# A change to a kernel

A Trainium2 kernel in raw Bass. Each change is traced through the code before it is run; then its result is given, and at the end why.

## The inputs

From the reference program:

~~~python
kernel_name = 'mk_early_fusion_d1_tok_img1024_r4_9fe0ab'
~~~

The reference program's inputs, by name, type and shape:

~~~text
x: float32 [64, 3, 224, 224]
txt: float32 [64, 32, 256]
L0_tok_W_embed: float32 [768, 256]
L0_tok_b_embed: float32 [256]
L0_tok_pos_embed: float32 [1, 196, 256]
L0_attn_Wq: float32 [256, 256]
L0_attn_Wk: float32 [256, 256]
L0_attn_Wv: float32 [256, 256]
L0_attn_Wo: float32 [256, 256]
L0_attn_bo: float32 [256]
L0_ffn_w_up: float32 [1024, 256]
L0_ffn_w_down: float32 [256, 1024]
~~~

## The kernel

This version passes the check below. Parts that the changes do not touch are left out, as marked.

~~~python
from contextlib import ExitStack
import numpy as np
import concourse.bass as bass
from concourse import mybir
ALU = mybir.AluOpType
ACT = mybir.ActivationFunctionType
AX = mybir.AxisListType
F32 = mybir.dt.float32
F32R = mybir.dt.float32r
F16 = mybir.dt.float16
BF16 = mybir.dt.bfloat16
B, C, SIDE, PATCH = 64, 3, 224, 16
NS = SIDE // PATCH
NPATCH = NS * NS
TXT = 32
S = NPATCH + TXT
R = S // 2
RP1 = NPATCH - R
D, H, HD, FF = 256, 16, 16, 1024
NPAIR = B // 2
T2 = 2 * S
TP = 2 * NPATCH
PROWS = 2 * C * NS
PCOLS = PATCH * SIDE
NFF = FF // 128
# ... lines 26 to 28 left out
ROUNDS = 6
# ... lines 30 to 33 left out
EPS = 1e-5
RMS_EPS = 1e-8
NEG = -1e30
DENSE = [("o", 0), ("o", 1), ("v", 0), ("pix", 0), ("pix", 1), ("pix", 2), ("pix", 3), ("pix", 4),
         ("emb", 0), ("pix", 5), ("x2t", 0), ("spare", 0), ("x2t", 1), ("up", 0), ("up", 1), ("up", 2), ("up", 3),
         ("up", 4), ("up", 5), ("up", 6), ("up", 7), ("mt", 0), ("emb", 1), ("ht", 0), ("ht", 1), ("v", 1),
         ("dn", 0), ("ss", 0), ("dn", 1), ("xt", 0), ("xt", 1), ("qk", 0), ("qk", 1), ("qk", 2), ("qk", 3), ("mt", 1)]
PER = {"pix": 6, "emb": 2, "up": 8, "o": 2, "ht": 2, "xt": 2, "qk": 4, "v": 2, "ss": 1,
       "dn": 2, "x2t": 2, "mt": 2}
LAG = {"pix": 0, "emb": 0, "ht": 0, "xt": 0, "qk": 0, "v": 1, "o": 3, "x2t": 3, "up": 3,
       "ss": 3, "dn": 3, "mt": 1}
# ... lines 45 to 52 stand in the diff
def build(nc, x, txt, w_embed, b_embed, pos, wqkvo, bo, w_upT, w_downT, out):
    with ExitStack() as ctx:
        def sb(name, shape, dt):
            return ctx.enter_context(nc.sbuf_tensor(name, shape, dt))
        def sem(name):
            return ctx.enter_context(nc.semaphore(name))
        ident = sb("ident", [128, 128], F32)
        idm = sb("idm", [128, R + 96], BF16)
        cmask = sb("cmask", [128, R + 96], BF16)
        onesb = sb("onesb", [128, 2], BF16)
# ... lines 63 to 66 left out
        wup = sb("wup", [128, 2, FF], BF16)
        wdn = sb("wdn", [128, NFF, D], BF16)
# ... lines 69 to 77 left out
        exps = sb("exps", [R, 2, 4], F32)
        aT = [sb("aT_hi", [128, 2, T2], F32R), sb("aT_lo", [128, 2, T2], F32R)]
        ct = [sb("ct_hi", [128, 2, T2], F32R), sb("ct_lo", [128, 2, T2], F32R)]
        qm = sb("qm", [128, 2, 2, 2, T2], F32)
        km = sb("km", [128, 2, 2, 2, T2], F32)
# ... lines 83 to 92 left out
        raw = cxraw[:, 2 * T2:4 * T2].rearrange("p (k y s) -> p k y s", k=2, y=2)
        xn = sb("xn", [R, 4 * D], F32)
        st2 = sb("st2", [R, 4, 6], F32)
        mv2 = sb("mv2", [R, 4, 2], F32)
        nb1 = sb("nb1", [R, 4], F32)
        nb2 = sb("nb2", [R, 4], F32)
        ve2 = sb("ve2", [R, 2, 4], F32)
        pw2 = sb("pw2", [R, 2, 4], F32)
        rm2 = sb("rm2", [R, 3, 4], F32)
        sc2 = sb("sc2", [R, 4], F32)
        xT2 = [sb("xT2_hi", [128, 2, T2], F16), sb("xT2_lo", [128, 2, T2], F16)]
        g = sb("g", [128, NFF, T2], F32)
        gl = sb("gl", [128, NFF, T2], F16)
        sq = sb("sq", [128, 4, T2], F32)
        acc = sb("acc", [128, T2], F32)
        accl = sb("accl", [128, T2], F16)
        ssq = sb("ssq", [R, 4, 4], F32)
# ... lines 110 to 120 left out
        dense = ctx.enter_context(nc.psum_tensor("dense", [128, 3, 512], F32))
        score = ctx.enter_context(nc.psum_tensor("score", [128, 4, 512], F32))
        pvps = ctx.enter_context(nc.psum_tensor("pvps", [128, 512], F32))
        s_we, s_wa, s_wt, s_row, s_txt = [sem(f"s_{z}") for z in ("we", "wa", "wt", "row", "txt")]
        s_pix = [sem(f"s_pix{i}") for i in range(2)]
        s_out = sem("s_out")
# ... lines 127 to 138 left out
        def count(per, pair, k):
            return (min(pair, NPAIR - 1) if isinstance(pair, int) else pair) * per + k
        def apart(eng):
            eng.sem_inc(s_apart, 1)
# ... lines 143 to 145 left out
        def live(pair):
            return not isinstance(pair, int) or 0 <= pair < NPAIR
# ... lines 148 to 174 left out
        def bank_of(name, k, pair=0):
            if pair == P and name in SPARE_BANK:
                return score[:, SPARE_BANK[name] + k]
            return dense[:, DENSE.index((name, k)) % 3]
        def hi_view(ap2d):
            return ap2d.bitcast(BF16)[:, 1::2]
        def col(blk, b):
            return b * S + blk * R
        last_pair = [km[0:R, P % 2].rearrange("p a b w -> p (a b) w"), sq[0:R]]
        def probs(pair, q):
# ... lines 185 to 190 stand in the diff
        block = ctx.enter_context(nc.Block())
        @block.sync
        def _(sp):
            xp = x.rearrange("b c (n q) w -> (b c n) (q w)", q=PATCH)
            def load_pixels(pair, ph):
                half = slice(ph * PCOLS // 2, (ph + 1) * PCOLS // 2)
                sp.dma_start(pixel_halves[ph], xp[bass.ds(pair * PROWS, PROWS), half]).then_inc(s_pix[ph], 16)
            load_pixels(0, 0)
            sp.dma_start(stage_e, w_embed).then_inc(s_we, 16)
            load_pixels(0, 1)
            sp.dma_start(posb[:], pos).then_inc(s_row, 16)
            sp.dma_start(brow, b_embed).then_inc(s_row, 16)
            sp.dma_start(stage_a, wqkvo).then_inc(s_wa, 16)
            sp.dma_start(borow[:], bo).then_inc(s_row, 16)
# ... lines 205 to 212 stand in the diff
                                     "p (b d) -> p b d", b=2)).then_inc(s_out, 16)
            def repack(pair, k):
                b, c = divmod(k, 2)
                sp.wait_ge(a["raw"], count(4, pair, k + 1))
                apart(sp)
                if k >= 2:
                    sp.wait_ge(v["cx"], count(4, pair, k - 1))
                    apart(sp)
                elif began(pair - 1):
                    sp.wait_ge(v["ct"], count(2, pair - 1, 2))
                    apart(sp)
                for y in range(2):
                    half = slice(64 * y, 64 * y + 64)
                    sp.dma_start(rs[half, k % 2], raw[1:128:2, k % 2, y]).then_inc(s_cx[k % 2], 16)
                    sp.dma_start(cx[half, c, b * S:b * S + S], raw[0:128:2, k % 2, y]).then_inc(s_cx[k % 2], 16)
            def step(t, hs):
                if live(t) and t + 1 < NPAIR:
                    sp.wait_ge(a["ro"], count(2, t, 1))
                    load_pixels(t + 1, 0)
                if live(t):
                    if isinstance(t, int) and t == 2:
                        sp.wait_ge(v["tern"], 2)
# ... lines 235 to 255 left out
        def _(eng):
            def mm(*args, **kw):
                return nc.tensor.matmul(*args, **kw)
            def three(ps, stat, mov, start, stop):
                mm(ps, stat[0], mov[0], start=start, stop=False)
                mm(ps, stat[1], mov[0], start=False, stop=False)
                return mm(ps, stat[0], mov[1], start=False, stop=stop)
            eng.wait_ge(p["w"], 7)
            def pixels(pair, k):
# ... lines 265 to 269 left out
                for i, n in enumerate(range(n0, n1)):
                    last = nc.tensor.transpose(ps[:, i * PROWS:(i + 1) * PROWS],
                                               patches[:, ph, n], ident[0:PROWS, 0:PROWS])
                last.then_inc(pe["pix"], 1)
            def embed(pair, m, ph):
# ... lines 275 to 280 left out
                for c in range(C):
                    mov = [q[:, ph].rearrange("p (b c n) -> p b c n", b=2, c=C)[:, :, c] for q in pT]
                    stat = [w[:, 2 * c + ph, m * 128:m * 128 + 128] for w in we]
                    last = three(o, stat, mov, ph == 0 and c == 0, ph == 1 and c == 2)
                if ph == 1:
                    last.then_inc(pe["emb"], 1)
            def hidden_rows(pair, blk):
# ... lines 288 to 292 left out
                for b in range(2):
                    for m in range(2):
                        c0 = b * NPATCH + blk * R
                        last = nc.tensor.transpose(ps[0:w, b * D + m * 128:b * D + m * 128 + 128],
                                                   hT[:, m, c0:c0 + w], ident[:])
                last.then_inc(pe["ht"], 1)
            def to_columns(pair, name, m, src):
                eng.wait_ge(*emptied(pair, name, m))
                ps = bank_of(name, m)
                for blk in range(2):
                    for b in range(2):
                        c0 = (2 * blk + b) * D + m * 128
                        last = nc.tensor.transpose(ps[:, col(blk, b):col(blk, b) + R], src[:, c0:c0 + 128],
                                                   ident[0:R, 0:R])
                last.then_inc(pe[name], 1)
            def queries_keys(pair, k):
# ... lines 309 to 319 left out
                for j in range(2):
                    for c in range(2):
                        if k == 0 and j == 0:
                            eng.wait_ge(v["xt"], count(2, pair, c + 1))
                        last = mm(ps[j], w_[j][c][0], aT[1][:, c], start=False, stop=(c == 1))
                    last.then_inc(pe["qk"], 1)
            def values(pair, k):
                eng.wait_ge(*emptied(pair, "v", k))
                b = 1 - k
                for blk in range(2):
                    for c in range(2):
                        last = three(bank_of("v", k)[0:R, blk * D:blk * D + D],
                                     [q[:, c, col(blk, b):col(blk, b) + R] for q in aT],
                                     [w[:, 2, c] for w in wa], c == 0, c == 1)
                last.then_inc(pe["v"], 1)
            def projection(pair, images=(0, 1)):
                for b in images:
                    eng.wait_ge(v["ct"], count(2, pair, b + 1))
                    for blk in range(2):
                        if b == 0:
                            eng.wait_ge(*emptied(pair, "o", blk))
                        for c in range(2):
# ... lines 342 to 348 stand in the diff
                ps = bank_of("up", m)
                if isinstance(pair, int) and pair == 0 and m == 0:
                    eng.wait_ge(v["tern"], 3)
                for i in range(2):
                    for c in range(2):
                        if m == 0:
                            eng.wait_ge((v if i else a)["x2t"], count(2, pair, c + 1))
                        last = mm(ps[:, 0:T2], wup[:, c, m * 128:m * 128 + 128], xT2[i][:, c],
                                  start=(c == 0 and i == 0), stop=(c == 1 and i == 1))
                last.then_inc(pe["up"], 1)
            def sum_squares(pair):
                eng.wait_ge(*emptied(pair, "ss", 0))
                ps = bank_of("ss", 0, pair)
                eng.wait_ge(v["accl"], count(1, pair, 1))
                for j in range(4):
                    c0 = col(j // 2, j % 2)
                    mm(ps[0:R, j:j + 1], hi_view(acc[:, c0:c0 + R]), onesb[:, 0:1], start=True, stop=False)
                    last = mm(ps[0:R, j:j + 1], accl[:, c0:c0 + R], onesb[:, 0:1], start=False, stop=True)
                last.then_inc(pe["ss"], 1)
            def down(pair, blk, part):
                if part == 0:
                    eng.wait_ge(*emptied(pair, "dn", blk))
                if blk == 0 and part < 2:
                    eng.wait_ge(v["gl"], count(8, pair, 4 * part + 4))
                b = part // 2
                c0 = col(blk, b)
                ps = bank_of("dn", blk, pair)[0:R, b * D:b * D + D]
                for m in range(4 * (part % 2), 4 * (part % 2) + 4):
                    mm(ps, hi_view(g[:, m, c0:c0 + R]), wdn[:, m], start=(m == 0), stop=False)
                    last = mm(ps, gl[:, m, c0:c0 + R], wdn[:, m], start=False, stop=(m == NFF - 1))
                if part == 3:
                    last.then_inc(pe["dn"], 1)
            def quad(i):
                return slice(32 * i, 32 * i + 32)
            def scores_columns(pair, q, emptied_by):
# ... lines 384 to 390 left out
                for r, kb, slot in COLUMNS[third]:
                    m, par = divmod(r, 2)
                    c0 = b * S + kb * R
                    for i in range(4):
                        last = mm(score[0:R, i, slot * R:(slot + 2 - kb) * R], km[quad(i), buf, m, par, c0:c0 + R],
# ... lines 396 to 398 left out
            def scores_rows(t, u, k):
# ... lines 400 to 405 left out
                for r, qb, slot in ROWS[third]:
                    m, par = divmod(r, 2)
                    c0 = b * S + qb * R
# ... lines 409 to 453 left out
            def step(t, hs):
                u = hs % 2
                A, Bm, Cc, Dd = live(t), live(t - 1), live(t - 2), live(t - 3)
                for k in range(ROUNDS):
# ... lines 458 to 494 left out
                    if Dd and k == 1:
                        eng.wait_ge(a["xn2"], count(4, t - 3, 4))
# ... lines 497 to 506 left out
                    if Dd and k == 4:
                        down(t - 3, 1, 2)
                        down(t - 3, 1, 3)
                    if A and k == 4:
                        eng.wait_ge(a["xn"], count(4, t, 4))
                        to_columns(t, "xt", 0, xn)
                        to_columns(t, "xt", 1, xn)
                    if A and k == 5:
# ... lines 515 to 520 stand in the diff
                projection(P)
                last_columns(2)
                weighted_values(L, 1)
                last_columns(3)
                weighted_values(L, 2)
                last_columns(4)
                last_columns(5)
                eng.wait_ge(a["xn2"], count(4, P, 4))
# ... lines 529 to 531 left out
                for m in range(2):
                    up(P, m)
                weighted_values(L, 5)
                for m in range(2, 8):
                    up(P, m)
                projection(L, (0,))
                down(P, 0, 0)
                down(P, 1, 0)
                projection(L, (1,))
# ... lines 541 to 559 stand in the diff
        def _(eng):
            act = nc.scalar.activation
            def reorder(pair, ph):
                eng.wait_ge(s_pix[ph], count(16, pair, 16))
                if ph == 0:
                    if began(pair - 4):
                        eng.wait_ge(pe["dn"], count(2, pair - 4, 2))
                    if began(pair - 1):
                        eng.wait_ge(pe["pix"], count(6, pair - 1, 6))
                act(patches[:, ph].rearrange("p n (q w) -> p q n w", q=8),
                    pixel_halves[ph].rearrange("p (q n w) -> p q n w", q=8, n=NS),
                    ACT.Copy).then_inc(a["ro"], 1)
            def pixels_hi(pair, k):
# ... lines 573 to 579 left out
                act(dst, src, ACT.Copy).then_inc(a["pix"], 1)
            def hi_part(name, m, dst, pair):
                eng.wait_ge(pe[name], count(2, pair, m + 1))
                act(dst[:, m], bank_of(name, m)[:, 0:T2], ACT.Copy).then_inc(a[name], 1)
            def exponential(pair, q):
# ... lines 585 to 599 left out
                act(probs(pair, q), score[0:R, :, 0:4 * R], ACT.Exp,
                    scale=float(HD) ** -0.5).then_inc(a["exp"], 1)
            def gelu(pair, m):
                eng.wait_ge(pe["up"], count(8, pair, m + 1))
                if m == 0:
                    if began(pair - 1):
                        eng.wait_ge(pe["dn"], count(2, pair - 1, 2))
                act(g[:, m], bank_of("up", m)[:, 0:T2], ACT.Gelu).then_inc(a["gelu"], 1)
            def square(pair, m):
                eng.wait_ge(a["gelu"], count(8, pair, m + 1))
                if m >= 4:
                    eng.wait_ge(p["acc"], count(7, pair, max(1, m - 4)))
                elif m == 0 and began(pair - 1):
                    eng.wait_ge(p["acc"], count(7, pair - 1, 7))
                act(sq[:, m % 4], g[:, m], ACT.Square).then_inc(a["sq"], 1)
            def queries(pair, u, m):
# ... lines 616 to 618 left out
                for par in range(2):
                    act(qm[:, par, u, m], bank_of("qk", 2 * m)[:, 0:T2], ACT.Copy,
                        scale=pmask[:, par:par + 1]).then_inc(a["q"], 1)
# ... lines 622 to 634 left out
            def normalized(src, dst, scale, bias, s_out_, s_bias, pair):
                eng.wait_ge(s_bias, count(1, pair, 1))
                for j in range(4):
                    act(dst[:, j * D:j * D + D], src[:, j * D:j * D + D], ACT.Identity,
                        bias=bias[:, j:j + 1], scale=scale[:, j:j + 1]).then_inc(s_out_, 1)
# ... lines 640 to 663 left out
            def step(t, hs):
# ... lines 665 to 667 left out
                for k in range(ROUNDS):
# ... lines 669 to 718 left out
                    if Dd and k == 1:
                        if began(t - 4):
                            eng.wait_ge(pe["up"], count(8, t - 4, 8))
                        hi_part("x2t", 0, xT2[0], t - 3)
                        hi_part("x2t", 1, xT2[0], t - 3)
                    if Dd and k == 2:
                        square(t - 3, 4)
                        square(t - 3, 5)
                    if Cc and k == 3:
                        context_hi(t - 2, 0)
                    if Cc and k == 5:
                        context_hi(t - 2, 1)
                    if A and k == 5:
                        queries(t, u, 1)
# ... lines 733 to 738 stand in the diff
                exponential(L, 3)
                unscaled(L, 1)
                exponential(L, 4)
                eng.wait_ge(pe["x2t"], count(2, P - 1, 2))
                normalized(h[0:R, P % 4], xn, sc2[:], nb2, a["xn2"], v["nb2"], P)
                exponential(L, 5)
                context_hi(L, 0)
                eng.wait_ge(pe["up"], count(8, P - 1, 8))
# ... lines 747 to 749 left out
                gelu(P, 0)
                gelu(P, 1)
                unscaled(L, 3)
                for m in range(2, 8):
                    gelu(P, m)
                context_hi(L, 1)
                eng.wait_ge(pe["pv"], count(4, L, 3))
# ... lines 757 to 774 stand in the diff
        def _(eng):
            tt, ts = nc.vector.tensor_tensor, nc.vector.tensor_scalar
            eng.memset(onesb[:], 1.0)
            for i, e in enumerate((-0.5, 0.5)):
                eng.memset(exps[:, i], e)
# ... lines 780 to 784 left out
            nc.vector.tensor_reduce(tmpm[:], ident[:].rearrange("p (i y d) -> p y i d", i=4, y=2), AX.X,
                                    ALU.add).then_inc(v["ones"], 1)
            nc.vector.tensor_reduce(fold, ident[:].rearrange("p (i c) -> p c i", i=4), AX.X,
                                    ALU.add).then_inc(v["ones"], 1)
            nc.vector.tensor_reduce(spare[:], ident[:, 0:128:16].rearrange("p (i y) -> p y i", y=2), AX.X,
                                    ALU.add).then_inc(v["ones"], 1)
# ... lines 791 to 793 left out
            ts(minus[:], spare[:], -1.0, None, ALU.mult).then_inc(v["ones"], 1)
# ... lines 795 to 828 left out
            def pixels_lo(pair, k):
                n0, n1 = NXG[k % 3]
                eng.wait_ge(a["pix"], count(6, pair, k + 1))
                src = bank_of("pix", k)[:, 0:(n1 - n0) * PROWS].rearrange("p (n r) -> p r n", r=PROWS)
                hi, lo = [q[:, k // 3].rearrange("p (r n) -> p r n", n=NS)[:, :, n0:n1] for q in
                          (pT[0][:].bitcast(F32), pT[1])]
                tt(lo, src, hi, ALU.subtract).then_inc(v["pix"], 1)
            def lo_part(name, m, hi, lo, pair):
                eng.wait_ge(a[name], count(2, pair, m + 1))
                tt(lo[:, m], bank_of(name, m)[:, 0:T2], hi[:, m], ALU.subtract).then_inc(v[name], 1)
# ... lines 839 to 849 left out
            def gelu_lo(pair, m):
                eng.wait_ge(a["gelu"], count(8, pair, m + 1))
                if m == 0 and began(pair - 1):
                    eng.wait_ge(pe["dn"], count(2, pair - 1, 2))
                tt(gl[:, m], g[:, m], hi_view(g[:, m]), ALU.subtract).then_inc(v["gl"], 1)
# ... lines 855 to 884 left out
            def maxima_in_queries(pair, buf, b):
                eng.wait_ge(pe["mt"], count(2, pair, b + 1))
                for par in range(2):
                    w = qm[:, par, buf, :, b * S:b * S + S]
                    last = nc.vector.scalar_tensor_tensor(
                        out=w, in0=bank_of("mt", b)[:, 0:T2].rearrange("p (m s) -> p m s", m=2),
                        scalar=spare[:, 1 - par:2 - par], in1=w, op0=ALU.mult, op1=ALU.add)
                last.then_inc(v["mq"], 1)
# ... lines 893 to 912 left out
            def scale_of(pair):
                eng.wait_ge(p["pw2"], count(1, pair, 1))
                tt(rm2[:, 0], pw2[:, 0], pw2[:, 1], ALU.mult).then_inc(v["rm2"], 1)
                eng.wait_ge(v["rm2"], count(3, pair, 1))
                ts(rm2[:, 1], rm2[:, 0], RMS_EPS, None, ALU.add).then_inc(v["rm2"], 1)
                eng.wait_ge(v["rm2"], count(3, pair, 2))
                nc.vector.reciprocal(rm2[:, 2], rm2[:, 1]).then_inc(v["rm2"], 1)
                eng.wait_ge(v["rm2"], count(3, pair, 3))
                if began(pair - 1):
                    eng.wait_ge(a["xn2"], count(4, pair - 1, 4))
                tt(sc2[:], pw2[:, 0], rm2[:, 2], ALU.mult).then_inc(v["sc2"], 1)
                eng.wait_ge(v["sc2"], count(1, pair, 1))
                bias_of(mv2, sc2[:], nb2, v["nb2"])
            def rms_of(pair):
                eng.wait_ge(p["ss"], count(1, pair, 1))
                ts(ssq[:, 3], ssq[:, 1], RMS_EPS, None, ALU.add).then_inc(v["rms"], 1)
                eng.wait_ge(v["rms"], count(2, pair, 1))
                nc.vector.reciprocal(ssq[:, 2], ssq[:, 3]).then_inc(v["rms"], 1)
                eng.wait_ge(v["rms"], count(2, pair, 2))
            def final(pair, hs, blk):
                eng.wait_ge(pe["dn"], count(2, pair, blk + 1))
                if blk == 0:
                    rms_of(pair)
                for b in range(2):
                    w = slice((2 * blk + b) * D, (2 * blk + b + 1) * D)
                    last = nc.vector.scalar_tensor_tensor(
                        out=h[0:R, hs, w], in0=bank_of("dn", blk, pair)[0:R, b * D:b * D + D],
                        scalar=ssq[:, 2, 2 * blk + b:2 * blk + b + 1], in1=h[0:R, hs, w],
                        op0=ALU.mult, op1=ALU.add)
                last.then_inc(v["fin"], 1)
            def step(t, hs):
                u = hs % 2
                A, Bm, Cc, Dd = live(t), live(t - 1), live(t - 2), live(t - 3)
                for k in range(ROUNDS):
                    if Bm and k == 1:
# ... lines 948 to 954 stand in the diff
                        lo_part("x2t", 0, xT2[0], xT2[1], t - 3)
                        lo_part("x2t", 1, xT2[0], xT2[1], t - 3)
                    if A and k == 4:
                        eng.wait_ge(p["rstd1"], count(1, t, 1))
                        if began(t - 1):
                            eng.wait_ge(a["xn"], count(4, t - 1, 4))
# ... lines 961 to 984 left out
                    if Dd and k == 0:
                        second_moments(t - 3)
                    if A and k == 0:
                        pixels_lo(t, 0)
                        pixels_lo(t, 1)
                        pixels_lo(t, 2)
                    if t == 0 and k == 0:
                        embedding_weights()
# ... lines 993 to 1008 stand in the diff
                        eng.wait_ge(v["h"], count(2, t, 2))
                        eng.wait_ge(s_txt, count(16, t, 16))
                        if began(t - 1):
                            eng.wait_ge(v["nb"], count(1, t - 1, 1))
# ... lines 1013 to 1016 left out
                        ts(ve1[:], mv1[:, :, 1:2].rearrange("p j o -> p (j o)"), EPS, None,
                           ALU.add).then_inc(v["ve1"], 1)
# ... lines 1019 to 1035 left out
            def second_moments(pair):
                residual(pair, pair % 4, 0)
                residual(pair, pair % 4, 1)
                eng.wait_ge(v["h2"], count(2, pair, 2))
                if began(pair - 1):
                    eng.wait_ge(v["nb2"], count(1, pair - 1, 1))
                moments(h[0:R, pair % 4], st2, mv2, v["st2"], v["mv2"], pair)
                eng.wait_ge(v["mv2"], count(4, pair, 4))
                if began(pair - 1):
                    eng.wait_ge(p["pw2"], count(1, pair - 1, 1))
                var = mv2[:, :, 1:2].rearrange("p j o -> p (j o)")
                ts(ve2[:, 0], var, EPS, None, ALU.add)
                nc.vector.tensor_copy(ve2[:, 1], var).then_inc(v["ve2"], 1)
            def low_sums(pair, sums=7):
                eng.wait_ge(p["acc"], count(7, pair, sums))
                if began(pair - 1):
                    eng.wait_ge(pe["ss"], count(1, pair - 1, 1))
                tt(accl[:], acc[:], hi_view(acc[:]), ALU.subtract).then_inc(v["accl"], 1)
            def mean_squares(pair):
                eng.wait_ge(pe["ss"], count(1, pair, 1))
# ... lines 1056 to 1061 stand in the diff
                scale_of(P)
                collect(L, 0)
                collect(L, 1)
                lo_part("x2t", 0, xT2[0], xT2[1], P)
                lo_part("x2t", 1, xT2[0], xT2[1], P)
                context_lo(L, 0)
                gelu_lo(P, 0)
                gelu_lo(P, 1)
                collect(L, 2)
# ... lines 1071 to 1106 stand in the diff
        def _(eng):
            tt, ts = nc.gpsimd.tensor_tensor, nc.gpsimd.tensor_scalar
            eng.memset(ident[:], 0.0).then_inc(p["w"], 1)
            eng.memset(cmask[:], 0.0).then_inc(p["w"], 1)
            eng.wait_ge(p["w"], 2)
            nc.gpsimd.affine_select(out=ident[:], in_=ident[:], compare_op=ALU.not_equal, fill=1.0, base=0,
                                    pattern=[[-1, 128]], channel_multiplier=1).then_inc(p["w"], 1)
            for i in range(4):
                eng.wait_ge(p["w"], 3 + i)
                rows = cmask[32 * i:32 * i + 32]
# ... lines 1117 to 1119 left out
            def causal(pair, gi):
                eng.wait_ge(a["exp"], count(ROUNDS, pair, gi + 1))
# ... lines 1122 to 1126 left out
            def accumulate(pair, m):
                eng.wait_ge(a["sq"], count(8, pair, m + 1))
                if m == 1:
                    if began(pair - 1):
                        eng.wait_ge(pe["ss"], count(1, pair - 1, 1))
                    if began(pair - 1):
                        eng.wait_ge(v["accl"], count(1, pair - 1, 1))
                else:
                    eng.wait_ge(p["acc"], count(7, pair, m - 1))
                tt(acc[:], sq[:, 0] if m == 1 else acc[:], sq[:, m % 4], ALU.add).then_inc(p["acc"], 1)
            def variance_powers(pair):
                eng.wait_ge(v["ve2"], count(1, pair, 1))
                if began(pair - 1):
                    eng.wait_ge(v["sc2"], count(1, pair - 1, 1))
                tt(pw2[:], ve2[:], exps[:], ALU.pow).then_inc(p["pw2"], 1)
            def square_roots(pair):
                eng.wait_ge(v["ss"], count(1, pair, 1))
                if began(pair - 1):
                    eng.wait_ge(v["rms"], count(2, pair - 1, 2))
                tt(ssq[:, 1], ssq[:, 0], exps[:, 1], ALU.pow).then_inc(p["ss"], 1)
            def step(t, hs):
                A, Dd = live(t), live(t - 3)
                for k in range(ROUNDS):
# ... lines 1150 to 1157 left out
                    if A and k == 3:
                        eng.wait_ge(v["ve1"], count(1, t, 1))
                        if began(t - 1):
                            eng.wait_ge(a["xn"], count(4, t - 1, 4))
                        tt(rstd1[:], ve1[:], exps[:, 0], ALU.pow).then_inc(p["rstd1"], 1)
                    pair, gi = columns_of(t, k)
                    if live(pair):
                        causal(pair, gi)
                    if A and k == 4:
                        eng.wait_ge(a["xn"], count(4, t, 4))
                        for j in range(4):
                            tt(h[0:R, hs, j * D:j * D + D], h[0:R, hs, j * D:j * D + D], borow[:],
                               ALU.add).then_inc(p["bo"], 1)
# ... lines 1171 to 1191 stand in the diff
           L0_attn_Wv, L0_attn_Wo, L0_attn_bo, L0_ffn_w_up, L0_ffn_w_down):
    import concourse.bacc as bacc
    from concourse.bass_utils import run_bass_kernel_spmd
    def contiguous(z):
        return np.ascontiguousarray(z)
    we = np.asarray(L0_tok_W_embed).reshape(6, 128, D).transpose(1, 0, 2).reshape(128, 6 * D)
    wq, wk, wv, wo = (np.asarray(z).T for z in (L0_attn_Wq, L0_attn_Wk, L0_attn_Wv, L0_attn_Wo))
    wo = wo.reshape(2, 4, 2, HD, D).transpose(0, 2, 1, 3, 4).reshape(D, D)
# ... lines 1200 to 1213 left out
    args = [nc.dram_tensor(n, z.shape, mybir.dt.from_np(z.dtype), kind="ExternalInput").ap()
# ... lines 1215 to 1219 left out
~~~

## The check

Each version is built for the chip and then run in the instruction-level simulator with its race detector on. The run must end, and the outputs must be finite and agree with the reference within bounds. A version can fail by a data race, a semaphore race, a deadlock, NaN or inf, wrong values, a read of memory that it has not written, or a refusal by the build. The simulator fills memory that was never written with NaN and refuses most reads of bytes that still belong to an earlier tile. The race detector takes semaphore waits and drains, with what follows from them, as order. Queue order serves between TensorE's matmuls and transposes, except in the row-tile case below; on another engine it does not order a compute instruction's write after an earlier compute instruction's read, whatever the distance. It also counts as data races, when nothing orders them, two engines on one PSUM bank and 32-partition quadrant, reads included; two matmuls from different row tiles of one tiling mode into one bank and quadrant; and two Pool instructions in which different Q7 cores both read or both write the same 16 partitions, the cores being counted from each operand's start partition. A wait on an engine's compute instruction covers its earlier compute instructions. Most reads of SBUF or PSUM bytes last written under another tensor's name are refused, padding included.

## Change 1, to the kernel above

~~~diff
--- before.py
+++ after.py
@@ -45,8 +45,7 @@
 assert len(DENSE) % 3 == 0
 P, L = NPAIR - 2, NPAIR - 1
 ENDING = ([(P, "o", 0), (P, "o", 1), (P, "x2t", 0), (P, "x2t", 1)] + [(P, "up", m) for m in range(8)]
-          + [(L, "o", 0), (L, "o", 1), (L, "x2t", 0), (L, "x2t", 1)]
-          + [(L, "up", m) for m in range(8)] + [(L, "dn", 0), (L, "ss", 0), (L, "dn", 1)])
+          + [(L, "o", 0), (L, "o", 1)])
 SPARE_BANK = {"dn": 0, "ss": 2}
 SEQUENCE = [(t - LAG[name], name, k) for t in range(NPAIR + 1) for name, k in DENSE
             if name != "spare" and 0 <= t - LAG[name] < NPAIR] + ENDING
@@ -185,6 +184,16 @@
             if pair == L and q in (2, 3):
                 return last_pair[q - 2]
             return pr[q % 2][:]
+        def image(ap, b):
+            return ap[:, :, b * S:b * S + S]
+        def pair_of(bank):
+            return bank[:, 0:T2].rearrange("p (y s) -> p y s", y=2)
+        def square_of(b, n):
+            return qm[:].rearrange("p a u m s -> p (a u m) s")[:, 4 * b + n]
+        def low_sum(b):
+            return km[:, L % 2, 0, b].bitcast(F16)[:, 0:T2]
+        def up_bank(n):
+            return pvps[:] if n % 2 else dense[:, 2]
         def steps(body):
             for t in range(NPAIR + 1):
                 body(t, t % 4)
@@ -205,8 +214,14 @@
             sp.dma_start(stage_u, w_upT).then_inc(s_wt, 16)
             for i in range(2):
                 sp.dma_start(stage_d[i], w_downT[:, 1024 * i:1024 * i + 1024]).then_inc(s_wt, 16)
+            def store_image(b):
+                sp.wait_ge(v["fin"], count(2, L, b + 1))
+                sp.dma_start(out[2 * L + b].rearrange("(k r) d -> r k d", k=2),
+                             h[0:R, L % 4].rearrange("p (k b d) -> p b k d", k=2, b=2)[:, b]).then_inc(s_out, 16)
             def store_result(pair, hs, blk):
-                if live(pair):
+                if pair == L:
+                    store_image(blk)
+                elif live(pair):
                     sp.wait_ge(v["fin"], count(2, pair, blk + 1))
                     sp.dma_start(out[bass.ds(pair * 2, 2), blk * R:blk * R + R].rearrange("b r d -> r b d"),
                                  h[0:R, hs, 2 * D * blk:2 * D * blk + 2 * D].rearrange(
@@ -342,7 +357,7 @@
                             last = three(bank_of("o", blk)[0:R, b * D:b * D + D],
                                          [q[:, c, col(blk, b):col(blk, b) + R] for q in ct],
                                          [w[:, 3, c] for w in wa], c == 0, c == 1)
-                        if b == 1:
+                        if b == 1 or pair == L:
                             last.then_inc(pe["o"], 1)
             def up(pair, m):
                 eng.wait_ge(*emptied(pair, "up", m))
@@ -515,6 +530,56 @@
                         queries_keys(t, 2)
                     if Bm and k == 5:
                         maxima_rows(t - 1, 1)
+            def last_columns_of(b):
+                eng.wait_ge(a["xn2"], count(4, L, 2 * b + 2))
+                if b == 0:
+                    eng.wait_ge(a["exp"], count(ROUNDS, L, ROUNDS))
+                else:
+                    eng.wait_ge(v["x2t"], count(2, L, 1))
+                for m in range(2):
+                    for blk in range(2):
+                        c0 = (2 * blk + b) * D + m * 128
+                        last = nc.tensor.transpose(score[:, 3, m * S + blk * R:m * S + blk * R + R],
+                                                   xn[:, c0:c0 + 128], ident[0:R, 0:R])
+                last.then_inc(pe["x2t"], 1)
+            def last_up(b, n):
+                i0 = 4 * b + n
+                if i0 == 0:
+                    eng.wait_ge(a["gelu"], count(8, P, 8))
+                elif i0 == 1:
+                    eng.wait_ge(a["raw"], count(4, L, 4))
+                else:
+                    eng.wait_ge(a["gelu"], count(8, L, i0 - 1))
+                for y in range(2):
+                    m = 2 * n + y
+                    for i in range(2):
+                        if n == 0 and y == 0:
+                            eng.wait_ge((v if i else a)["x2t"], count(2, L, b + 1))
+                        for c in range(2):
+                            last = mm(up_bank(n)[:, y * S:y * S + S], wup[:, c, m * 128:m * 128 + 128],
+                                      xT2[i][:, c, b * S:b * S + S], start=(c == 0 and i == 0), stop=(c == 1 and i == 1))
+                last.then_inc(pe["up"], 1)
+            def last_down(b, blk):
+                eng.wait_ge(v["h2"], count(2, L, 2))
+                eng.wait_ge(v["gl"], count(8, L, 4 * b + 4))
+                c0 = col(blk, b)
+                for m in range(NFF):
+                    mm(dense[0:R, blk, b * D:b * D + D], hi_view(g[:, m, c0:c0 + R]), wdn[:, m],
+                       start=(m == 0), stop=False)
+                    last = mm(dense[0:R, blk, b * D:b * D + D], gl[:, m, c0:c0 + R], wdn[:, m],
+                              start=False, stop=(m == NFF - 1))
+                last.then_inc(pe["dn"], 1)
+            def last_sums(b):
+                eng.wait_ge(v["x2t"], count(2, L, 2))
+                eng.wait_ge(v["accl"], count(1, L, b + 1))
+                for blk in range(2):
+                    j = 2 * blk + b
+                    for y in range(2):
+                        c0 = y * S + blk * R
+                        o = score[0:R, 3, T2 + j:T2 + j + 1]
+                        mm(o, hi_view(square_of(b, 0)[:, c0:c0 + R]), onesb[:, 0:1], start=(y == 0), stop=False)
+                        last = mm(o, low_sum(b)[:, c0:c0 + R], onesb[:, 0:1], start=False, stop=(y == 1))
+                last.then_inc(pe["ss"], 1)
             def last_columns(q):
                 scores_columns(L, q, (a["exp"], count(ROUNDS, L, q)))
             def ending():
@@ -541,19 +606,21 @@
                 for blk in range(2):
                     for part in range(1, 4):
                         down(P, blk, part)
-                eng.wait_ge(a["xn2"], count(4, L, 4))
-                to_columns(L, "x2t", 0, xn)
-                to_columns(L, "x2t", 1, xn)
-                for m in range(6):
-                    up(L, m)
+                last_columns_of(0)
+                last_up(0, 0)
+                last_up(0, 1)
+                last_columns_of(1)
+                last_up(0, 2)
+                last_up(0, 3)
+                for n in range(4):
+                    last_up(1, n)
+                last_down(0, 0)
                 sum_squares(P)
-                for m in range(6, 8):
-                    up(L, m)
-                for part in range(4):
-                    down(L, 0, part)
-                for part in range(4):
-                    down(L, 1, part)
-                sum_squares(L)
+                last_down(0, 1)
+                last_sums(0)
+                last_down(1, 0)
+                last_sums(1)
+                last_down(1, 1)
             steps(step)
             ending()
         @block.scalar
@@ -733,6 +800,22 @@
                         odd_keys(t, u, 1)
                     if following and k == 5:
                         reorder(t + 1, 0)
+            def last_normalized(b):
+                eng.wait_ge(v["nb2"], count(1, L, b + 1))
+                for j in (b, 2 + b):
+                    act(xn[:, j * D:j * D + D], h[0:R, L % 4, j * D:j * D + D], ACT.Identity,
+                        bias=nb2[:, j:j + 1], scale=sc2[:, j:j + 1]).then_inc(a["xn2"], 1)
+            def last_hi(b):
+                eng.wait_ge(pe["x2t"], count(2, L, b + 1))
+                act(image(xT2[0], b), pair_of(score[:, 3]), ACT.Copy).then_inc(a["x2t"], 1)
+            def last_gelu(b, n):
+                eng.wait_ge(pe["up"], count(8, L, 4 * b + n + 1))
+                act(image(g[:, 2 * n:2 * n + 2], b), pair_of(up_bank(n)), ACT.Gelu).then_inc(a["gelu"], 1)
+            def last_square(b, n):
+                eng.wait_ge(a["gelu"], count(8, L, 4 * b + n + 1))
+                if b == 0 and n == 0:
+                    eng.wait_ge(pe["st"], count(ROUNDS, L, ROUNDS))
+                act(pair_of(square_of(b, n)), image(g[:, 2 * n:2 * n + 2], b), ACT.Square).then_inc(a["sq"], 1)
             def ending():
                 exponential(L, 2)
                 unscaled(L, 0)
@@ -757,18 +840,23 @@
                 for m in range(4):
                     square(P, m)
                 eng.wait_ge(pe["x2t"], count(2, P, 2))
-                normalized(h[0:R, L % 4], xn, sc2[:], nb2, a["xn2"], v["nb2"], L)
+                last_normalized(0)
                 square(P, 4)
                 square(P, 5)
+                last_normalized(1)
                 eng.wait_ge(pe["up"], count(8, P, 8))
-                hi_part("x2t", 0, xT2[0], L)
-                hi_part("x2t", 1, xT2[0], L)
+                last_hi(0)
+                last_hi(1)
                 square(P, 6)
                 square(P, 7)
-                for m in range(8):
-                    gelu(L, m)
-                for m in range(8):
-                    square(L, m)
+                eng.wait_ge(pe["dn"], count(2, P, 2))
+                for b in range(2):
+                    for n in range(4):
+                        last_gelu(b, n)
+                        if b == 1:
+                            last_square(0, n)
+                for n in range(4):
+                    last_square(1, n)
             steps(step)
             ending()
         @block.vector
@@ -948,7 +1036,6 @@
                         maxima_unit(t - 1, k, (0,))
                     if A and k == 1:
                         pixels_lo(t, 3)
-                        pixels_lo(t, 4)
                     if Dd and k == 1:
                         scale_of(t - 3)
                     if Dd and k == 2:
@@ -993,16 +1080,17 @@
                     if t == 2 and k == 0:
                         ternary(0, 1)
                     if A and k == 1:
+                        pixels_lo(t, 4)
                         pixels_lo(t, 5)
                     if Cc and k == 1:
                         collect(t - 2, 0)
                     if Dd and k == 2:
                         for m in range(8):
                             gelu_lo(t - 3, m)
+                    if Bm and k == 2:
+                        maxima_in_queries(t - 1, 1 - u, 0)
                     if Cc and k == 2:
                         collect(t - 2, 1)
-                    if Bm and k == 2:
-                        maxima_in_queries(t - 1, 1 - u, 0)
                     if A and k == 3:
                         hidden(t, hs, 0)
                         hidden(t, hs, 1)
@@ -1056,6 +1144,78 @@
                 if began(pair - 1):
                     eng.wait_ge(p["ss"], count(1, pair - 1, 1))
                 ts(ssq[:, 0], bank_of("ss", 0, pair)[0:R, 0:4], 1.0 / FF, None, ALU.mult).then_inc(v["ss"], 1)
+            def last_residual(b):
+                eng.wait_ge(pe["o"], count(2, L, 2 * b + 2))
+                if b == 0:
+                    eng.wait_ge(p["bo"], count(4, L, 4))
+                rows = h[0:R, L % 4].rearrange("p (k b d) -> p b k d", k=2, b=2)[:, b]
+                tt(rows, dense[0:R, 0:2, b * D:b * D + D], rows, ALU.add).then_inc(v["h2"], 1)
+            def last_moments(b):
+                eng.wait_ge(v["h2"], count(2, L, b + 1))
+                eng.wait_ge(v["nb2"], count(1, P, 1))
+                for j in (b, 2 + b):
+                    eng.bn_stats(st2[:, j], h[0:R, L % 4, j * D:j * D + D]).then_inc(v["st2"], 1)
+                eng.wait_ge(v["st2"], count(4, L, 2 * b + 2))
+                apart(eng)
+                for j in (b, 2 + b):
+                    eng.bn_aggr(mv2[:, j], st2[:, j]).then_inc(v["mv2"], 1)
+                eng.wait_ge(v["mv2"], count(4, L, 2 * b + 2))
+                eng.wait_ge(p["pw2"], count(1, P, 1))
+                var = mv2[:, b:4:2, 1:2].rearrange("p j o -> p (j o)")
+                ts(ve2[:, 0, b:4:2], var, EPS, None, ALU.add)
+                nc.vector.tensor_copy(ve2[:, 1, b:4:2], var).then_inc(v["ve2"], 1)
+            def last_scale(b):
+                js = slice(b, 4, 2)
+                eng.wait_ge(p["pw2"], count(1, L, b + 1))
+                tt(rm2[:, 0, js], pw2[:, 0, js], pw2[:, 1, js], ALU.mult).then_inc(v["rm2"], 1)
+                eng.wait_ge(v["rm2"], count(3, L, 3 * b + 1))
+                ts(rm2[:, 1, js], rm2[:, 0, js], RMS_EPS, None, ALU.add).then_inc(v["rm2"], 1)
+                eng.wait_ge(v["rm2"], count(3, L, 3 * b + 2))
+                nc.vector.reciprocal(rm2[:, 2, js], rm2[:, 1, js]).then_inc(v["rm2"], 1)
+                eng.wait_ge(v["rm2"], count(3, L, 3 * b + 3))
+                eng.wait_ge(a["xn2"], count(4, P, 4))
+                tt(sc2[:, js], pw2[:, 0, js], rm2[:, 2, js], ALU.mult).then_inc(v["sc2"], 1)
+                eng.wait_ge(v["sc2"], count(1, L, b + 1))
+                nc.vector.scalar_tensor_tensor(out=nb2[:, js], in0=mv2[:, js, 0:1].rearrange("p j o -> p (j o)"),
+                                               scalar=-1.0, in1=sc2[:, js], op0=ALU.mult,
+                                               op1=ALU.mult).then_inc(v["nb2"], 1)
+            def last_lo(b):
+                eng.wait_ge(a["x2t"], count(2, L, b + 1))
+                tt(image(xT2[1], b), pair_of(score[:, 3]), image(xT2[0], b), ALU.subtract).then_inc(v["x2t"], 1)
+            def last_gelu_lo(b, n):
+                eng.wait_ge(a["gelu"], count(8, L, 4 * b + n + 1))
+                if b == 0 and n == 0:
+                    eng.wait_ge(pe["dn"], count(2, P, 2))
+                high = g[:].bitcast(BF16)[:, 2 * n:2 * n + 2, 2 * b * S + 1:2 * b * S + 2 * S:2]
+                tt(image(gl[:, 2 * n:2 * n + 2], b), image(g[:, 2 * n:2 * n + 2], b), high,
+                   ALU.subtract).then_inc(v["gl"], 1)
+            def last_low_sums(b):
+                for i, (m, n) in enumerate(((0, 1), (2, 3), (0, 2))):
+                    if i < 2:
+                        eng.wait_ge(a["sq"], count(8, L, 4 * b + n + 1))
+                    else:
+                        eng.wait_ge(v["acc"], 3 * b + 2)
+                    tt(square_of(b, m), square_of(b, m), square_of(b, n), ALU.add).then_inc(v["acc"], 1)
+                eng.wait_ge(v["acc"], 3 * b + 3)
+                tt(low_sum(b), square_of(b, 0), hi_view(square_of(b, 0)), ALU.subtract).then_inc(v["accl"], 1)
+            def last_mean_squares(b):
+                eng.wait_ge(pe["ss"], count(1, L, b + 1))
+                eng.wait_ge(p["ss"], count(1, L, b))
+                ts(ssq[:, 0, b:4:2], score[0:R, 3, T2 + b:T2 + 4:2], 1.0 / FF, None, ALU.mult).then_inc(v["ss"], 1)
+            def last_final(b):
+                eng.wait_ge(p["ss"], count(1, L, b + 1))
+                ts(ssq[:, 3, b:4:2], ssq[:, 1, b:4:2], RMS_EPS, None, ALU.add).then_inc(v["rms"], 1)
+                eng.wait_ge(v["rms"], count(2, L, 2 * b + 1))
+                nc.vector.reciprocal(ssq[:, 2, b:4:2], ssq[:, 3, b:4:2]).then_inc(v["rms"], 1)
+                eng.wait_ge(v["rms"], count(2, L, 2 * b + 2))
+                eng.wait_ge(pe["dn"], count(2, L, 2 * b + 2))
+                for blk in range(2):
+                    j = 2 * blk + b
+                    w = slice(j * D, j * D + D)
+                    last = nc.vector.scalar_tensor_tensor(
+                        out=h[0:R, L % 4, w], in0=dense[0:R, blk, b * D:b * D + D], scalar=ssq[:, 2, j:j + 1],
+                        in1=h[0:R, L % 4, w], op0=ALU.mult, op1=ALU.add)
+                last.then_inc(v["fin"], 1)
             def ending():
                 maxima_in_queries(L, L % 2, 1)
                 second_moments(P)
@@ -1071,36 +1231,34 @@
                 gelu_lo(P, 2)
                 gelu_lo(P, 3)
                 collect(L, 3)
+                gelu_lo(P, 4)
                 context_lo(L, 1)
-                gelu_lo(P, 4)
-                gelu_lo(P, 5)
-                gelu_lo(P, 6)
-                gelu_lo(P, 7)
-                second_moments(L)
-                scale_of(L)
-                lo_part("x2t", 0, xT2[0], xT2[1], L)
-                lo_part("x2t", 1, xT2[0], xT2[1], L)
-                gelu_lo(L, 0)
-                gelu_lo(L, 1)
+                last_residual(0)
+                last_moments(0)
+                for m in range(5, 8):
+                    gelu_lo(P, m)
+                last_residual(1)
+                last_moments(1)
+                last_scale(0)
+                last_scale(1)
+                last_lo(0)
+                last_lo(1)
+                for n in range(4):
+                    last_gelu_lo(0, n)
+                last_gelu_lo(1, 0)
+                last_gelu_lo(1, 1)
                 low_sums(P)
-                for m in range(2, 5):
-                    gelu_lo(L, m)
+                last_gelu_lo(1, 2)
+                last_gelu_lo(1, 3)
+                last_low_sums(0)
+                last_low_sums(1)
                 mean_squares(P)
-                for m in range(5, 8):
-                    gelu_lo(L, m)
+                last_mean_squares(0)
                 final(P, P % 4, 0)
                 final(P, P % 4, 1)
-                eng.wait_ge(p["acc"], count(7, L, 5))
-                for m in (6, 7):
-                    eng.wait_ge(a["sq"], count(8, L, m + 1))
-                    if m == 7:
-                        eng.wait_ge(v["acc"], 1)
-                    tt(acc[:], acc[:], sq[:, m % 4], ALU.add).then_inc(v["acc"], 1)
-                eng.wait_ge(v["acc"], 2)
-                low_sums(L, 5)
-                mean_squares(L)
-                final(L, L % 4, 0)
-                final(L, L % 4, 1)
+                last_mean_squares(1)
+                last_final(0)
+                last_final(1)
             steps(step)
             ending()
         @block.gpsimd
@@ -1171,21 +1329,30 @@
                     if Dd and k == 2:
                         for m in range(4, 8):
                             accumulate(t - 3, m)
+            def last_powers(b):
+                js = slice(b, 4, 2)
+                eng.wait_ge(v["ve2"], count(1, L, b + 1))
+                eng.wait_ge(v["sc2"], count(1, P, 1))
+                tt(pw2[:, :, js], ve2[:, :, js], exps[:, :, js], ALU.pow).then_inc(p["pw2"], 1)
+            def last_roots(b):
+                js = slice(b, 4, 2)
+                eng.wait_ge(v["ss"], count(1, L, b + 1))
+                eng.wait_ge(v["rms"], count(2, P, 2))
+                tt(ssq[:, 1, js], ssq[:, 0, js], exps[:, 1, js], ALU.pow).then_inc(p["ss"], 1)
             def ending():
                 causal(L, 2)
                 variance_powers(P)
                 causal(L, 3)
                 causal(L, 4)
                 causal(L, 5)
-                variance_powers(L)
-                for m in range(1, 8):
+                last_powers(0)
+                accumulate(P, 1)
+                last_powers(1)
+                for m in range(2, 8):
                     accumulate(P, m)
-                accumulate(L, 1)
-                accumulate(L, 2)
                 square_roots(P)
-                for m in range(3, 6):
-                    accumulate(L, m)
-                square_roots(L)
+                for b in range(2):
+                    last_roots(b)
             steps(step)
             ending()
 def kernel(x, txt, L0_tok_W_embed, L0_tok_b_embed, L0_tok_pos_embed, L0_attn_Wq, L0_attn_Wk,
~~~

### Trace

1. Hunks in order.
 - ENDING loses L's x2t, up, dn and ss entries.
 - New views are `image`, `pair_of`, `square_of` (in qm), `low_sum` (in km) and `up_bank` (pvps or dense bank 2).
 - SP stores L by image.
 - `projection` increments pe["o"] for both images of L.
 - PE gains `last_columns_of` (score bank 3), `last_up`, `last_down` (dense banks 0 and 1) and `last_sums` (score bank 3, columns T2+j), with a new ending order.
 - ACT gains `last_normalized`, `last_hi`, `last_gelu` and `last_square`.
 - Vector moves `pixels_lo(t, 4)` and `maxima_in_queries`, gains the per-image `last_*` functions and gets a new ending order.
 - Pool gains `last_powers` and `last_roots`, and L's accumulates go.

2. Constants: NPATCH = 196, S = 228, R = 114, T2 = 456, D = 256, P = 30, L = 31. A bank holds 512 fp32. `last_sums` columns 456 to 459 fit. `up_bank` uses 2·228 = 456 columns and fits. `square_of` indexes (a u m) = 8 rows with 4b+n = 0..7, each T2 fp32, which fits. `low_sum` reads one km row of T2 fp32 as F16 and takes its first 456 halves, which fits.

3. Pixel order. Vector still runs `pixels_lo` 4 and then 5 in round 1, now in the later block of the same round. v["pix"] keeps its order of increments. `maxima_in_queries` now stands before `collect(t-2, 1)`, so it no longer waits behind it. Nothing printed turns this into a cycle, though the bodies of `collect` and `emptied` are left out.

4. Counts of pe["o"] for L. Before it there are 62. `projection(L, (0,))` gives 63 and 64, and `projection(L, (1,))` gives 65 and 66. `last_residual(0)` waits for `count(2, L, 2)` = 64 and `last_residual(1)` for 66. Both waits name single increments from one in-order engine.

5. Is the read in `last_residual(0)` apart from the matmuls of image 1? It reads `dense[0:R, 0:2, b * D:b * D + D]`, banks 0 and 1, columns 0 to 255, partitions 0 to 113, as soon as pe["o"] is 64. The PE queue then holds `down(P, 0, 0)`, `down(P, 1, 0)` and `projection(L, (1,))`. The last writes `bank_of("o", blk)[0:R, 256:512]`. ("o", 0) and ("o", 1) are DENSE entries 0 and 1, so these are dense banks 0 and 1, the same quadrants.

6. What holds `projection(L, (1,))` back? Its printed waits are `eng.wait_ge(v["ct"], count(2, pair, b + 1))`, which is 64, and `if b == 0: eng.wait_ge(*emptied(...))`, which is skipped for b = 1. The 64th v["ct"] belongs to `context_lo(L, 1)`, which Vector issues just before `last_residual(0)`. A wait on it covers Vector's earlier instructions, not the residual that follows.

7. Could the two downs carry the order? `down(P, 0, 0)` waits for `v["gl"]` at `count(8, P, 4)`, which is `gelu_lo(P, 3)`, earlier on Vector. The other wait is `emptied(P, "dn", ·)`, whose body is left out. For P these use score banks 0 and 1 through SPARE_BANK, so there is no cause for that wait to name v["h2"] of L. The first PE wait on v["h2"] of L in the printed code is in `last_down`, well after `projection(L, (1,))`.

8. In the other direction, Vector waits only for 64, so it does not wait for image 1's matmuls either. PE writes and a Vector read in one bank and quadrant are unordered. The columns are disjoint, but the Trainium skill's PSUM page says a collision goes by bank and quadrant, not by address. The old order had `second_moments(L)` after both images of the projection, since pe["o"] was incremented only at b == 1. Splitting it per image removed that order.

9. Score bank 3 raises the same question. `last_mean_squares(0)` reads `score[0:R, 3, T2 + b:T2 + 4:2]` after pe["ss"] reaches 32. PE goes on with `last_down(1, 0)` and `last_sums(1)`, which writes columns 457 and 459 of that bank. `last_sums(1)` waits for v["x2t"] at 64 and v["accl"] at 33. The latter comes from `last_low_sums(1)`, which stands before `mean_squares(P)` and `last_mean_squares(0)` on Vector. `last_down(1, 0)` waits only for v["h2"] and v["gl"], both earlier still. This is a second unordered pair on one bank.

10. Bank 3 during the x2t phase: `last_columns_of(1)` waits for `v["x2t"]` at `count(2, L, 1)`, which is `last_lo(0)`, and that covers `last_hi(0)` through a["x2t"]. The reads of image 0 there are closed, unlike step 9.

11. ssq reuse: `last_final(0)` rewrites `ssq[:, 2, 0:4:2]`, which final(P) reads as a scalar. It first waits for v["rms"] at `count(2, L, 1)` = 63, an increment of an instruction after final(P), so the earlier reads are covered. `last_mean_squares(0)` waits for p["ss"] at 31, so `square_roots(P)` has read row 0. `last_mean_squares(1)` waits for 32, from `last_roots(0)`.

12. Deadlock on the roots: `last_roots(0)` needs v["ss"] at 32 and v["rms"] at 62. Vector gives the first in `last_mean_squares(0)` and the second in `final(P, P % 4, 0)`, and waits for p["ss"] at 32 only afterwards. pe["dn"] for P is complete before `last_columns_of(0)`. No cycle is seen. pe["dn"] for L reaches 64 after `last_down(0, 1)` and 66 after `last_down(1, 1)`, as `last_final` wants.

13. `last_up` on dense bank 2: index 0 waits for gelu(P, 7), whose bank is entry 20 mod 3 = 2. Index 1 takes pvps after a["raw"] of L. Later indices wait for the gelu two back. This closes. Pool's `last_powers` works on SBUF only with legal operands.

14. Weighing: the build and the semaphore counts look sound, and the values would be right if timing spared the banks. The missing orders of steps 5 to 8 and step 9 hold in the synchronisation graph whatever the timing. The first to be met is `last_residual(0)` reading dense banks 0 and 1 against the matmuls of `projection(L, (1,))`. The forecast is a data race in the form of a PSUM bank conflict.

Verdict before the run: it fails with a data race (chance of passing: 7 in 100).

### Result

The version failed with a data race.

~~~text
PsumBankConflict: PSUM bank conflict (core 0): PE WRITE(dense) and the earlier DVE READ(dense) both use PSUM bank 0, partitions 0-31, and nothing orders them: the earlier instruction is DVE instruction #2640 and engine PE is only synchronized with DVE instructions through #2639.
Prior Instruction I-31884 : DVE TensorTensor wait:S[p_bo]>=128 out=[dt.float32@h_set+3072:[[4096, 114], [512, 2], [1, 256]]] in=[dt.float32@dense_set:[[1536, 114], [512, 2], [1, 256]], dt.float32@h_set+3072:[[4096, 114], [512, 2], [1, 256]]] op=AluOpType.add  update:S[v_h2]++1
Current Instruction I-22089 :  PE Matmult wait:S[v_ct]>=64 out=[dt.float32@dense_set+256:[[1536, 114], [1, 256]]] in=[dt.float32r@wa_hi_set+1536:[[2048, 128], [1, 256]], dt.float32r@ct_hi_set+228:[[912, 128], [1, 114]]] start_tensor_calc=True stop_tensor_calc=False tile_size=(128, 128) tile_position=(0, 0) 
~~~

## Trying a fix

Steps 5 to 8: DVE #2640, `last_residual(0)`, reads dense bank 0 while PE writes image 1 behind v_ct>=64. `projection` needs v["h2"] 63. Step 9's pair needs v["ss"] 32. Likewise `last_final(0)` reads dense bank 1 beside `last_down(1, 1)`, which needs v["fin"] 63.

~~~diff
--- before.py
+++ after.py
@@ -351,4 +351,6 @@
                 for b in images:
                     eng.wait_ge(v["ct"], count(2, pair, b + 1))
+                    if pair == L and b == 1:
+                        eng.wait_ge(v["h2"], count(2, L, 1))
                     for blk in range(2):
                         if b == 0:
@@ -563,4 +565,6 @@
                 eng.wait_ge(v["h2"], count(2, L, 2))
                 eng.wait_ge(v["gl"], count(8, L, 4 * b + 4))
+                if b == 1 and blk == 1:
+                    eng.wait_ge(v["fin"], count(2, L, 1))
                 c0 = col(blk, b)
                 for m in range(NFF):
@@ -573,4 +577,6 @@
                 eng.wait_ge(v["x2t"], count(2, L, 2))
                 eng.wait_ge(v["accl"], count(1, L, b + 1))
+                if b == 1:
+                    eng.wait_ge(v["ss"], count(1, L, 1))
                 for blk in range(2):
                     j = 2 * blk + b
~~~

Each added wait names the Vector read that must end before PE writes its bank again. None closes a cycle: `last_residual(0)` needs pe["o"] 64, `last_mean_squares(0)` needs pe["ss"] 32, and `last_final(0)` needs pe["dn"] 64 and, through `last_mean_squares(1)`, pe["ss"] 33, all issued earlier on PE. `last_down(1, 0)` precedes that 33. The remaining risk is a later fault in the long new ending, hidden until now or resting on left-out lines. Chance of passing: 82 in 100.

The patched version passed the check.

The run confirms the patched program as a whole, not any wait alone; it was not run on a chip. The patch cures the fault. It gives up PE overlap: image 1's projection waits for `last_residual(0)`, `last_sums(1)` for `last_mean_squares(0)`, and `last_down(1, 1)` for `last_final(0)`, which stands behind both finals of P. That last pair could instead be ordered by `last_final(0)` waiting for pe["dn"] at 66, at the price of image 0's early store.

## Why change 1 failed

The rule, from the check and the PSUM page, goes by bank and quadrant, so disjoint columns do not help. In the kernel before the change pe["o"] rose only at `if b == 1:`, once per block after both images had been written to its bank, so a wait on that increment covered every projection matmul into the bank.

On a chip, the page measured a TensorE write overlapping a VectorE read in one bank and quadrant as PSUM_COLLISION with mostly wrong reads, so an overlap in time would do harm; this kernel's chip timing was not run.

The trace in hindsight. The forecast was right. Steps 5 to 8 decided it and name the reported pair. Step 7 leaned on the unseen body of `emptied`, and step 13's pvps claim on the unseen `unscaled`; the message settles the former for this pair. Step 9's second conflict was real by the printed waits, though no run reported it, and the patched version orders it. Missed: `last_final(0)` reads dense banks 0 and 1 after pe["dn"] reaches 64, and nothing holds `last_down(1, 1)` back from writing bank 1 meanwhile; step 12 checked only the counts. `last_down(1, 0)` was already ordered before that read, because `last_mean_squares(1)`, earlier on Vector, waits for pe["ss"] at 33, which `last_sums(1)` gives after it on PE.

To carry over. When a counter that covered a whole PSUM bank is split so that half can be read early, check whether the other half's matmuls into that bank and 32-partition quadrant are ordered before or after the read, and do so at every later reader of the split.
